# Pacing the row gathers on the GpSimd queue in the attention stage: a filler memset with its own semaphore between the gathers of one slot

A Trainium2 kernel in raw Bass, reviewed for correctness before it was run.

## The reference

~~~python
import numpy as np
import jax
import jax.numpy as jnp
def _softmax(x, axis=-1):
    return jax.nn.softmax(x, axis=axis)
def _gelu(x):
    return jax.nn.gelu(x, approximate=True)
def _silu(x):
    return jax.nn.silu(x)
def _sigmoid(x):
    return jax.nn.sigmoid(x)
def _layernorm(x, axis=-1, eps=1e-05):
    m = jnp.mean(x, axis=axis, keepdims=True)
    v = jnp.var(x, axis=axis, keepdims=True)
    return (x - m) / jnp.sqrt(v + eps)
def _scatter_add(tgt, idx, src, axis=0):
    return tgt.at[idx].add(src)
def _segment_sum(src, seg, n):
    return jax.ops.segment_sum(src, seg, n)
kernel_name = 'mk_gnn_ffn_d1_gnn_r8_17f448'
def setup_inputs(seed: int=0):
    np.random.seed(seed)
    _w = jnp.asarray
    def _rec_inputs():
        import jax
        import jax.numpy as jnp
        _gk = jax.random.key(seed)
        x = -0.0003713 + 1 * jax.random.normal(jax.random.fold_in(_gk, 1), (6250, 256), jnp.float32)
        _s = jax.random.randint(jax.random.fold_in(_gk, 2), (100000,), 0, 6250, jnp.int32)
        _d = jax.random.randint(jax.random.fold_in(_gk, 3), (100000,), 0, 6250, jnp.int32)
        _loop = jnp.arange(6250, dtype=jnp.int32)
        src = jnp.concatenate([_s, _d, _loop])
        dst = jnp.concatenate([_d, _s, _loop])
        _o = jnp.argsort(dst, stable=True)
        src = src[_o]
        dst = dst[_o]
        edge_attr_64 = 0.000189758 + 1.00013 * jax.random.normal(jax.random.fold_in(_gk, 11), (206250, 64), jnp.float32)
        return (x, src, dst, edge_attr_64)
    x, src, dst, edge_attr_64 = _rec_inputs()
    def _L0_gnn_setup():
        import jax, jax.numpy as jnp
        import numpy as np
        N, E, HID, HEADS, EDIM = (6250, 100000, 256, 8, 64)
        C = HID // HEADS
        def _layernorm(x, g, b, eps=1e-05):
            mu = jnp.mean(x, axis=-1, keepdims=True)
            var = jnp.var(x, axis=-1, keepdims=True)
            return (x - mu) * jax.lax.rsqrt(var + eps) * g + b
        def _transformer_conv(x, edge_index, edge_attr, Wq, bq, Wk, bk, Wv, bv, We, Wskip, bskip, Wbeta):
            n = x.shape[0]
            src, dst = (edge_index[0], edge_index[1])
            q = (x @ Wq.T + bq).reshape(n, HEADS, C)
            k = (x @ Wk.T + bk).reshape(n, HEADS, C)
            v = (x @ Wv.T + bv).reshape(n, HEADS, C)
            e = (edge_attr @ We.T).reshape(-1, HEADS, C)
            k_e = k[src] + e
            v_e = v[src] + e
            alpha = jnp.sum(q[dst] * k_e, axis=-1) / np.sqrt(C)
            amax = jax.ops.segment_max(alpha, dst, num_segments=n)
            amax = jnp.where(jnp.isfinite(amax), amax, 0.0)
            ex = jnp.exp(alpha - amax[dst])
            denom = jax.ops.segment_sum(ex, dst, num_segments=n)
            alpha = ex / (denom[dst] + 1e-16)
            out = jax.ops.segment_sum(v_e * alpha[..., None], dst, num_segments=n)
            out = out.reshape(n, HEADS * C)
            x_r = x @ Wskip.T + bskip
            beta = jax.nn.sigmoid(jnp.concatenate([out, x_r, out - x_r], axis=-1) @ Wbeta.T)
            return beta * x_r + (1.0 - beta) * out
        key = jax.random.key(seed)
        ks = jax.random.split(key, 20)
        s_in = 1.0 / np.sqrt(HID)
        s_e = 1.0 / np.sqrt(EDIM)
        s_ff = 1.0 / np.sqrt(4 * HID)
        s_b = 1.0 / np.sqrt(3 * HID)
        return {'x': jax.random.normal(ks[0], (N, HID), jnp.float32), 'edge_index': jax.random.randint(ks[1], (2, E), 0, N, jnp.int32), 'edge_attr': jax.random.normal(ks[2], (E, EDIM), jnp.float32), 'Wq': jax.random.uniform(ks[3], (HID, HID), jnp.float32, -s_in, s_in), 'bq': jnp.zeros((HID,), jnp.float32), 'Wk': jax.random.uniform(ks[4], (HID, HID), jnp.float32, -s_in, s_in), 'bk': jnp.zeros((HID,), jnp.float32), 'Wv': jax.random.uniform(ks[5], (HID, HID), jnp.float32, -s_in, s_in), 'bv': jnp.zeros((HID,), jnp.float32), 'We': jax.random.uniform(ks[6], (HID, EDIM), jnp.float32, -s_e, s_e), 'Wskip': jax.random.uniform(ks[7], (HID, HID), jnp.float32, -s_in, s_in), 'bskip': jnp.zeros((HID,), jnp.float32), 'Wbeta': jax.random.uniform(ks[8], (1, 3 * HID), jnp.float32, -s_b, s_b), 'ln1_g': jnp.ones((HID,), jnp.float32), 'ln1_b': jnp.zeros((HID,), jnp.float32), 'ln2_g': jnp.ones((HID,), jnp.float32), 'ln2_b': jnp.zeros((HID,), jnp.float32), 'W1': jax.random.uniform(ks[9], (4 * HID, HID), jnp.float32, -s_in, s_in), 'b1': jnp.zeros((4 * HID,), jnp.float32), 'W2': jax.random.uniform(ks[10], (HID, 4 * HID), jnp.float32, -s_ff, s_ff), 'b2': jnp.zeros((HID,), jnp.float32)}
    _L0_gnn_all = _L0_gnn_setup()
    _L0_gnn_in = {k: v for k, v in _L0_gnn_all.items() if k in ('Wq', 'bq', 'Wk', 'bk', 'Wv', 'bv', 'We', 'Wskip', 'bskip', 'Wbeta', 'ln1_g', 'ln1_b', 'ln2_g', 'ln2_b', 'W1', 'b1', 'W2', 'b2')}
    del _L0_gnn_all
    def _L0_ffn_setup():
        import jax, jax.numpy as jnp
        import numpy as np
        B, A = (512, 8)
        IN, OUT = (256, 256)
        SH1, SH2 = (256, 128)
        EH1, EH2 = (128, 64)
        E, TOPK = (4, 2)
        def _shared_mlp(x, W1, b1, W2, b2, W3, b3):
            h = jax.nn.relu(x @ W1 + b1)
            h = jax.nn.relu(h @ W2 + b2)
            return h @ W3 + b3
        def _experts_mlp(x, eW1, eb1, eW2, eb2, eW3, eb3):
            h = jax.nn.relu(jnp.einsum('baf,efh->ebah', x, eW1) + eb1[:, None, None, :])
            h = jax.nn.relu(jnp.einsum('ebah,ehg->ebag', h, eW2) + eb2[:, None, None, :])
            o = jnp.einsum('ebag,ego->ebao', h, eW3) + eb3[:, None, None, :]
            return jnp.moveaxis(o, 0, -1)
        key = jax.random.key(seed)
        ks = jax.random.split(key, 16)
        s = 0.05
        return {'x': jax.random.normal(ks[0], (B, A, IN), jnp.float32), 'sW1': jax.random.normal(ks[1], (IN, SH1), jnp.float32) * s, 'sb1': jnp.zeros((SH1,), jnp.float32), 'sW2': jax.random.normal(ks[2], (SH1, SH2), jnp.float32) * s, 'sb2': jnp.zeros((SH2,), jnp.float32), 'sW3': jax.random.normal(ks[3], (SH2, OUT), jnp.float32) * s, 'sb3': jnp.zeros((OUT,), jnp.float32), 'eW1': jax.random.normal(ks[4], (E, IN, EH1), jnp.float32) * s, 'eb1': jnp.zeros((E, EH1), jnp.float32), 'eW2': jax.random.normal(ks[5], (E, EH1, EH2), jnp.float32) * s, 'eb2': jnp.zeros((E, EH2), jnp.float32), 'eW3': jax.random.normal(ks[6], (E, EH2, OUT), jnp.float32) * s, 'eb3': jnp.zeros((E, OUT), jnp.float32), 'gW': jax.random.normal(ks[7], (IN, E), jnp.float32) * s, 'gb': jnp.zeros((E,), jnp.float32)}
    _L0_ffn_all = _L0_ffn_setup()
    _L0_ffn_in = {k: v for k, v in _L0_ffn_all.items() if k in ('sW1', 'sb1', 'sW2', 'sb2', 'sW3', 'sb3', 'eW1', 'eb1', 'eW2', 'eb2', 'eW3', 'eb3', 'gW', 'gb')}
    del _L0_ffn_all
    return {'x': x, 'src': src, 'dst': dst, 'edge_attr_64': edge_attr_64, 'L0_gnn_Wq': _L0_gnn_in['Wq'], 'L0_gnn_bq': _L0_gnn_in['bq'], 'L0_gnn_Wk': _L0_gnn_in['Wk'], 'L0_gnn_bk': _L0_gnn_in['bk'], 'L0_gnn_Wv': _L0_gnn_in['Wv'], 'L0_gnn_bv': _L0_gnn_in['bv'], 'L0_gnn_We': _L0_gnn_in['We'], 'L0_gnn_Wskip': _L0_gnn_in['Wskip'], 'L0_gnn_bskip': _L0_gnn_in['bskip'], 'L0_gnn_Wbeta': _L0_gnn_in['Wbeta'], 'L0_gnn_ln1_g': _L0_gnn_in['ln1_g'], 'L0_gnn_ln1_b': _L0_gnn_in['ln1_b'], 'L0_gnn_ln2_g': _L0_gnn_in['ln2_g'], 'L0_gnn_ln2_b': _L0_gnn_in['ln2_b'], 'L0_gnn_W1': _L0_gnn_in['W1'], 'L0_gnn_b1': _L0_gnn_in['b1'], 'L0_gnn_W2': _L0_gnn_in['W2'], 'L0_gnn_b2': _L0_gnn_in['b2'], 'L0_ffn_sW1': _L0_ffn_in['sW1'], 'L0_ffn_sb1': _L0_ffn_in['sb1'], 'L0_ffn_sW2': _L0_ffn_in['sW2'], 'L0_ffn_sb2': _L0_ffn_in['sb2'], 'L0_ffn_sW3': _L0_ffn_in['sW3'], 'L0_ffn_sb3': _L0_ffn_in['sb3'], 'L0_ffn_eW1': _L0_ffn_in['eW1'], 'L0_ffn_eb1': _L0_ffn_in['eb1'], 'L0_ffn_eW2': _L0_ffn_in['eW2'], 'L0_ffn_eb2': _L0_ffn_in['eb2'], 'L0_ffn_eW3': _L0_ffn_in['eW3'], 'L0_ffn_eb3': _L0_ffn_in['eb3'], 'L0_ffn_gW': _L0_ffn_in['gW'], 'L0_ffn_gb': _L0_ffn_in['gb']}
def reference(x, src, dst, edge_attr_64, L0_gnn_Wq, L0_gnn_bq, L0_gnn_Wk, L0_gnn_bk, L0_gnn_Wv, L0_gnn_bv, L0_gnn_We, L0_gnn_Wskip, L0_gnn_bskip, L0_gnn_Wbeta, L0_gnn_ln1_g, L0_gnn_ln1_b, L0_gnn_ln2_g, L0_gnn_ln2_b, L0_gnn_W1, L0_gnn_b1, L0_gnn_W2, L0_gnn_b2, L0_ffn_sW1, L0_ffn_sb1, L0_ffn_sW2, L0_ffn_sb2, L0_ffn_sW3, L0_ffn_sb3, L0_ffn_eW1, L0_ffn_eb1, L0_ffn_eW2, L0_ffn_eb2, L0_ffn_eW3, L0_ffn_eb3, L0_ffn_gW, L0_ffn_gb):
    import jax
    import jax.numpy as jnp
    def _L0_gnn_ref(x, edge_index, edge_attr, Wq, bq, Wk, bk, Wv, bv, We, Wskip, bskip, Wbeta, ln1_g, ln1_b, ln2_g, ln2_b, W1, b1, W2, b2):
        import jax, jax.numpy as jnp
        import numpy as np
        N, E, HID, HEADS, EDIM = (6250, 100000, 256, 8, 64)
        C = HID // HEADS
        def _layernorm(x, g, b, eps=1e-05):
            mu = jnp.mean(x, axis=-1, keepdims=True)
            var = jnp.var(x, axis=-1, keepdims=True)
            return (x - mu) * jax.lax.rsqrt(var + eps) * g + b
        def _transformer_conv(x, edge_index, edge_attr, Wq, bq, Wk, bk, Wv, bv, We, Wskip, bskip, Wbeta):
            n = x.shape[0]
            src, dst = (edge_index[0], edge_index[1])
            q = (x @ Wq.T + bq).reshape(n, HEADS, C)
            k = (x @ Wk.T + bk).reshape(n, HEADS, C)
            v = (x @ Wv.T + bv).reshape(n, HEADS, C)
            e = (edge_attr @ We.T).reshape(-1, HEADS, C)
            k_e = k[src] + e
            v_e = v[src] + e
            alpha = jnp.sum(q[dst] * k_e, axis=-1) / np.sqrt(C)
            amax = jax.ops.segment_max(alpha, dst, num_segments=n)
            amax = jnp.where(jnp.isfinite(amax), amax, 0.0)
            ex = jnp.exp(alpha - amax[dst])
            denom = jax.ops.segment_sum(ex, dst, num_segments=n)
            alpha = ex / (denom[dst] + 1e-16)
            out = jax.ops.segment_sum(v_e * alpha[..., None], dst, num_segments=n)
            out = out.reshape(n, HEADS * C)
            x_r = x @ Wskip.T + bskip
            beta = jax.nn.sigmoid(jnp.concatenate([out, x_r, out - x_r], axis=-1) @ Wbeta.T)
            return beta * x_r + (1.0 - beta) * out
        h = _transformer_conv(x, edge_index, edge_attr, Wq, bq, Wk, bk, Wv, bv, We, Wskip, bskip, Wbeta)
        x = _layernorm(x + h, ln1_g, ln1_b)
        h = jax.nn.gelu(x @ W1.T + b1, approximate=False) @ W2.T + b2
        return _layernorm(x + h, ln2_g, ln2_b)
    def _L0_ffn_ref(x, sW1, sb1, sW2, sb2, sW3, sb3, eW1, eb1, eW2, eb2, eW3, eb3, gW, gb):
        import jax, jax.numpy as jnp
        import numpy as np
        B, A = (512, 8)
        IN, OUT = (256, 256)
        SH1, SH2 = (256, 128)
        EH1, EH2 = (128, 64)
        E, TOPK = (4, 2)
        def _shared_mlp(x, W1, b1, W2, b2, W3, b3):
            h = jax.nn.relu(x @ W1 + b1)
            h = jax.nn.relu(h @ W2 + b2)
            return h @ W3 + b3
        def _experts_mlp(x, eW1, eb1, eW2, eb2, eW3, eb3):
            h = jax.nn.relu(jnp.einsum('baf,efh->ebah', x, eW1) + eb1[:, None, None, :])
            h = jax.nn.relu(jnp.einsum('ebah,ehg->ebag', h, eW2) + eb2[:, None, None, :])
            o = jnp.einsum('ebag,ego->ebao', h, eW3) + eb3[:, None, None, :]
            return jnp.moveaxis(o, 0, -1)
        all_out = _experts_mlp(x, eW1, eb1, eW2, eb2, eW3, eb3)
        shared = _shared_mlp(x, sW1, sb1, sW2, sb2, sW3, sb3)
        gates = jax.nn.softmax(x @ gW + gb, axis=-1)
        topv, topi = jax.lax.top_k(gates, TOPK)
        topw = jax.nn.softmax(topv, axis=-1)
        sel = jnp.take_along_axis(all_out, topi[:, :, None, :], axis=-1)
        gated = jnp.sum(sel * topw[:, :, None, :], axis=-1)
        return shared + gated
    edge_index = jnp.stack([src, dst])
    x = x + _L0_gnn_ref(_layernorm(x, axis=-1), edge_index, edge_attr_64, L0_gnn_Wq, L0_gnn_bq, L0_gnn_Wk, L0_gnn_bk, L0_gnn_Wv, L0_gnn_bv, L0_gnn_We, L0_gnn_Wskip, L0_gnn_bskip, L0_gnn_Wbeta, L0_gnn_ln1_g, L0_gnn_ln1_b, L0_gnn_ln2_g, L0_gnn_ln2_b, L0_gnn_W1, L0_gnn_b1, L0_gnn_W2, L0_gnn_b2)
    x = x + _L0_ffn_ref(_layernorm(x, axis=-1)[None], L0_ffn_sW1, L0_ffn_sb1, L0_ffn_sW2, L0_ffn_sb2, L0_ffn_sW3, L0_ffn_sb3, L0_ffn_eW1, L0_ffn_eb1, L0_ffn_eW2, L0_ffn_eb2, L0_ffn_eW3, L0_ffn_eb3, L0_ffn_gW, L0_ffn_gb)[0]
    return x
_drawn_inputs = setup_inputs
def setup_inputs(seed=0):
    import zlib
    import numpy as np
    out = dict(_drawn_inputs(seed))
    spreads = {'L0_gnn_bq': (0.0, 0.8),
     'L0_gnn_bk': (0.0, 2.0),
     'L0_gnn_bv': (0.0, 0.276),
     'L0_gnn_bskip': (0.0, 0.317),
     'L0_gnn_ln1_g': (1.0, 0.2),
     'L0_gnn_ln1_b': (0.0, 0.1),
     'L0_gnn_ln2_g': (1.0, 0.2),
     'L0_gnn_ln2_b': (0.0, 0.1),
     'L0_gnn_b1': (0.0, 0.463),
     'L0_gnn_b2': (0.0, 0.1),
     'L0_ffn_sb1': (0.0, 0.772),
     'L0_ffn_sb2': (0.0, 0.373),
     'L0_ffn_sb3': (0.0, 0.1),
     'L0_ffn_eb1': (0.0, 2.0),
     'L0_ffn_eb2': (0.0, 0.8),
     'L0_ffn_eb3': (0.0, 0.1),
     'L0_ffn_gb': (0.0, 0.687)}
    factors = {'L0_gnn_Wk': 3.831}
    for name, (base, spread) in spreads.items():
        noise = np.random.default_rng([zlib.crc32(name.encode()), seed]).standard_normal(out[name].shape)
        drawn = base * np.exp(spread * noise) if base else spread * noise
        out[name] = jnp.asarray(drawn.astype(out[name].dtype))
    for name, factor in factors.items():
        out[name] = (out[name] * factor).astype(out[name].dtype)
    return out
~~~

## The kernel before

This version passed the check below.

Parts that the change does not touch are left out, as marked.

~~~python
from contextlib import ExitStack
import numpy as np
import concourse.bass as bass
from concourse import mybir
F32 = mybir.dt.float32
I32 = mybir.dt.int32
U32 = mybir.dt.uint32
ALU = mybir.AluOpType
ACT = mybir.ActivationFunctionType
AX = mybir.AxisListType
P = 128
BIG = 1.0e30
FLOOR = 1.0e29
LN_EPS = 1e-5
def mean_and_var(dve, ch, stats, mean, var, n):
    ch.step(dve.tensor_tensor(mean[:, :], stats[:, :, 1], stats[:, :, 4], ALU.subtract))
    ch.step(dve.tensor_tensor(var[:, :], mean[:, :], mean[:, :], ALU.mult))
    ch.step(dve.scalar_tensor_tensor(out=var[:, :], in0=var[:, :], scalar=n / 4.0, in1=stats[:, :, 2], op0=ALU.mult, op1=ALU.add))
    ch.step(dve.tensor_tensor(var[:, :], var[:, :], stats[:, :, 5], ALU.add))
    ch.step(dve.tensor_scalar(var[:, :], var[:, :], 1.0 / n, None, ALU.mult))
    ch.step(dve.tensor_tensor(mean[:, :], stats[:, :, 1], stats[:, :, 4], ALU.add))
    ch.step(dve.tensor_scalar(mean[:, :], mean[:, :], 0.5, None, ALU.mult))
def build(nc, a, out):
    N = out.shape[0]
    D = a["x"].shape[1]
    NP = a["x"].shape[0]
    NB = NP // P
    H = 8
    C = D // H
    DE = a["edge_attr"].shape[1]
    GN = P // H
    GB = P // GN
    NG = NB * GB
    T = a["tiles"]
    CH = T * P
    E = a["edges"]
    NCH = a["dst"].shape[0] // P
    KD = D // P
    CW = C + 1
    SCALE = 1.0 / float(np.sqrt(C))
    SLOTS = 4
    W7 = 7 if NB % 7 == 0 else 1
    N7 = NB // W7
    HID = a["W1T"].shape[1]
    KH = HID // P
    NE = a["gW"].shape[1]
    EH2 = a["eW2"].shape[2]
    ON = GN // 2
    NO = 2 * NG
    OW = CH // 2
    TO = T // 2
    HP = P // 2
    SW = OW + HP
    KB = SW // P
    HR = P // C
    assert T == 5 and KB * P == SW and DE == HP
    KV = 2 * D
    FP = KV + DE
    ZW = D + DE
    K3 = DE + GN
    BC = -(-(NO + 1) // P)
    SKIP = float(1 << 17)
    assert NP <= SKIP / 2
    xn_d = nc.dram_tensor("xn_rows", [NP, D], F32, kind="Internal").ap()
    kv_d = nc.dram_tensor("kv_rows", [NP, KV], F32, kind="Internal").ap()
    q_d = nc.dram_tensor("q_cols", [KD, P, NP + P], F32, kind="Internal").ap()
    src_d = nc.dram_tensor("src_front", [HP + a["src"].shape[0]], I32, kind="Internal").ap()
    bk_d = nc.dram_tensor("bk_row", [D], F32, kind="Internal").ap()
    bound_d = nc.dram_tensor("bounds", [BC * P], I32, kind="Internal").ap()
# ... lines 70 to 75 left out
    def sem(name):
        return top.enter_context(nc.semaphore(name))
# ... lines 78 to 84 left out
    with top:
        def sbt(stack, name, shape, dt=F32):
            return stack.enter_context(nc.sbuf_tensor(name, shape, dt))
        def pst(stack, name, shape, dt=F32):
            return stack.enter_context(nc.psum_tensor(name, shape, dt))
        ident = sbt(top, "ident", [P, P])
        U = sbt(top, "U", [P, NB, H * CW])
# ... lines 92 to 95 left out
        with mid:
# ... lines 97 to 105 left out
            with ExitStack() as s1:
# ... lines 107 to 156 left out
                WKT = 2
                with nc.Block() as block:
# ... lines 159 to 207 left out
                    def _(pool):
# ... lines 209 to 256 left out
                        chp.step(pool.tensor_scalar(posb[:, :], posb[:, :], 0.5, SKIP, ALU.add, ALU.mult))
                        pool.sem_inc(sel_ready, 1)
                        pool.wait_ge(rows_gathered, 16 * BC)
                        for i in range(N7):
# ... lines 261 to 264 left out
                    def _(dve):
# ... lines 266 to 284 left out
                        ch.step(dve.tensor_copy(rowi[:, :], cnt[:, :]))
                        dve.sem_inc(rowi_ready, 1)
                        dve.wait_ge(tiles_seen, NB)
                        mean_and_var(dve, ch, stats, mean, var, D)
                        dve.sem_inc(stats_done, 1)
                        def normalize(i):
                            if i >= 2:
# ... lines 292 to 314 left out
                        dve.tensor_copy(starti[:, :], cnt[:, :]).then_inc(start_ready, 1)
                        dve.wait_ge(bias_landed, 32)
                        for i in range(N7):
                            rows_out(i)
                            if i + 2 < N7:
                                normalize(i + 2)
                            if i == 0:
                                dve.wait_ge(bounds_landed, 32)
                                ch.step(dve.tensor_copy(srowf[:, :], srow[:, :]))
                                ch.step(dve.tensor_sub(lens[:, :], srowf[:, 1:NO + 1], srowf[:, 0:NO]))
                                ch.step(dve.tensor_reduce(mlen[:, :], lens[:, :], AX.X, ALU.max))
                                ch.step(dve.tensor_scalar(passes[:, :], mlen[:, :], 1.0, None, ALU.max))
                                ch.step(dve.tensor_scalar(offs[:, 0:NO], srowf[:, 0:NO], float(E), None, ALU.min))
                                ch.step(dve.tensor_copy(browf[:, :], brow[:, :]))
                                ch.step(dve.tensor_sub(lenb[:, 0:NO], browf[:, 1:NO + 1], browf[:, 0:NO]))
                                ch.step(dve.tensor_scalar(lenb[:, 0:NO], lenb[:, 0:NO], SKIP, None, ALU.mult))
                    @block.scalar
                    def _(act):
                        ch = Chain(act, "act1")
                        act.wait_ge(wv_landed, 16)
                        for f in range(KD):
                            act.wait_ge(tp_filled, f + 1)
                            act.activation(Wkv[:, f, 0:D], tp[f % 2][:, 0:D], ACT.Copy).then_inc(tp_emptied, 1)
                        act.wait_ge(stats_done, 1)
                        act.activation(lnv[:, :], var[:, :], ACT.Ln, bias=epsc[:, 0:1]).then_inc(rstd_done, 1)
                        act.wait_ge(rstd_done, 1)
                        act.activation(rstd[:, :], lnv[:, :], ACT.Exp, scale=-0.5).then_inc(rstd_done, 1)
                        ch.step(act.mul(bqs[:, :], bq[:, :], SCALE))
                        def transposed(i, j):
                            n = WKT + i * W7 + j
                            act.wait_ge(tp_filled, n + 1)
                            act.activation(xT[i % 2][:, :, j * P:(j + 1) * P], tp[n % 2][:, 0:KD * P].rearrange(
                                "p (k n) -> p k n", n=P), ACT.Copy).then_inc(tp_emptied, 1)
                        for j in range(W7):
                            transposed(0, j)
                        for i in range(N7):
                            if i >= 2:
                                act.wait_ge(q_stored[i % 2], 16 * (i // 2 + (i % 2 == 0)))
                            for n, (h0, w) in enumerate(q_steps):
                                for c in range(KD):
                                    k = i * Q7 + n * KD + c
                                    act.wait_ge(q_filled, k + 1)
                                    act.activation(qs[i % 2][:, c, h0 * P:(h0 + w) * P], pq[k % 2][:, 0:w * P],
                                                   ACT.Identity, bias=bqs[:, c:c + 1], scale=SCALE).then_inc(q_emptied, 1)
                            if i + 1 < N7:
                                for j in range(W7):
                                    transposed(i + 1, j)
                    @block.tensor
                    def _(pe):
                        pe.wait_ge(consts_ready, 2)
                        pe.wait_ge(wq_landed, 48)
                        for f in range(KD):
                            for o in range(KD):
                                t = pe.transpose(tp[f % 2][:, o * P:(o + 1) * P], Wk[:, o, f * P:(f + 1) * P], ident[:, :])
                            t.then_inc(tp_filled, 1)
                        def transpose_rows(i, j):
                            n = WKT + i * W7 + j
                            pe.wait_ge(xn_ready, i * W7 + j + 1)
                            pe.wait_ge(tp_emptied, n - 1)
                            for c in range(KD):
                                t = pe.transpose(tp[n % 2][:, c * P:(c + 1) * P], xs[i % 2][:, j, c * P:(c + 1) * P], ident[:, :])
                            t.then_inc(tp_filled, 1)
                        def project_rows(i, j):
                            n = i * W7 + j
                            if n >= 3:
                                pe.wait_ge(kv_emptied, n - 2)
                            for f in range(KD):
                                m = pe.matmul(pkv[n % 3][:, :], xT[i % 2][:, f, j * P:(j + 1) * P], Wkv[:, f, :],
                                              start=(f == 0), stop=(f == KD - 1))
                            m.then_inc(kv_filled, 1)
                        for j in range(W7):
                            transpose_rows(0, j)
                        for i in range(N7):
                            for n, (h0, w) in enumerate(q_steps):
                                pe.wait_ge(tp_emptied, WKT + i * W7 + h0 + w)
                                for c in range(KD):
                                    k = i * Q7 + n * KD + c
                                    if k >= 2:
                                        pe.wait_ge(q_emptied, k - 1)
                                    for f in range(KD):
                                        m = pe.matmul(pq[k % 2][:, 0:w * P], WqT[:, f, c * P:(c + 1) * P],
                                                      xT[i % 2][:, f, h0 * P:(h0 + w) * P], start=(f == 0), stop=(f == KD - 1))
                                    m.then_inc(q_filled, 1)
                            for j in range(W7):
                                project_rows(i, j)
                                if i + 1 < N7:
                                    transpose_rows(i + 1, j)
            with ExitStack() as s2:
                F = [sbt(s2, f"F{i}", [P, T, FP]) for i in range(SLOTS)]
                F3 = [sbt(s2, f"F3{i}", [P, CH]) for i in range(SLOTS)]
                srci = [sbt(s2, f"srci{i}", [P, 2 * KB], I32) for i in range(GB)]
                srcg = [sbt(s2, f"srcg{i}", [P, 2 * KB], I32) for i in range(GB)]
                FT = [sbt(s2, f"FT{i}", [P, KD, CH]) for i in range(2)]
                qb = [sbt(s2, f"qb{i}", [P, KD, HP]) for i in range(2)]
                qh = [sbt(s2, f"qh{i}", [P, KD, HP // ON, KD, C]) for i in range(2)]
                Pw = sbt(s2, "Pw", [P, SW])
                PT = sbt(s2, "PT", [P, KB, P])
                Zs = sbt(s2, "Zs", [P, ZW])
                outT = sbt(s2, "outT", [P, KD, 2, HP])
                zeaT = sbt(s2, "zeaT", [P, HR, 2, HP])
                nM = sbt(s2, "nM", [P, NB, GB])
                nMo = sbt(s2, "nMo", [P, GB])
                nMn = sbt(s2, "nMn", [P, GB])
                nmx = sbt(s2, "nmx", [P, GB])
                dM = sbt(s2, "dM", [P, GB])
                corr = sbt(s2, "corr", [P, GB])
                lsum = sbt(s2, "lsum", [P, GB])
                cdiag = sbt(s2, "cdiag", [P, GB, GN])
                ldiag = sbt(s2, "ldiag", [P, GB, GN])
                We = sbt(s2, "We", [P, KD, DE])
                Utmp = sbt(s2, "Utmp", [P, H, CW])
                ring = [pst(s2, f"ring{i}", [P, 4 * P]) for i in range(2)]
                pS = pst(s2, "pS", [P, 4 * P])
                pPT = pst(s2, "pPT", [P, 4 * P])
                pZ = pst(s2, "pZ", [P, 4 * P])
                pZv = pst(s2, "pZv", [P, 4 * P])
                pZe = pst(s2, "pZe", [P, 4 * P])
                pM = pst(s2, "pM", [P, 4 * P])
                HB = GB // 2
                PAIRS = [(t, min(t + 2, T)) for t in range(0, T, 2)]
                RB = len(PAIRS) * GB
                RING0 = 2 * len(PAIRS)
                assert RB % 2 == 0 and GB == 2 * SLOTS and len(PAIRS) == KB
                we_landed = sem("we_landed")
                qb_landed = [sem(f"qb_landed{i}") for i in range(2)]
                qh_ready = [sem(f"qh_ready{i}") for i in range(2)]
                idx_landed = [sem(f"idx_landed{i}") for i in range(GB)]
                f3_landed = [sem(f"f3_landed{i}") for i in range(SLOTS)]
                gathered = [sem(f"gathered{i}") for i in range(SLOTS)]
                IDX, F3N, AHEAD = 32, 64, 6
                slot_free, idx_ready = sem("slot_free"), sem("idx_ready")
                ea_filled, ea_emptied, ea_turns = sem("ea_filled"), sem("ea_emptied"), sem("ea_turns")
                load_turns, gather_turns = sem("load_turns"), sem("gather_turns")
                neq_done, pass_ready = sem("neq_done"), sem("pass_ready")
                ring_filled, ring_emptied = sem("ring_filled"), sem("ring_emptied")
                g3_filled, g3_emptied = sem("g3_filled"), sem("g3_emptied")
                s_done, max_done, p_done = sem("s_done"), sem("max_done"), sem("p_done")
                pt_filled, pt_emptied = sem("pt_filled"), sem("pt_emptied")
                z_out, zt_filled, copied = sem("z_out"), sem("zt_filled"), sem("copied")
                dM_done, corr_done, cdiag_done, proj_done, merged = (
                    sem("dM_done"), sem("corr_done"), sem("cdiag_done"), sem("proj_done"), sem("merged"))
                blank, cut = sem("blank"), sem("cut")
                def long_loop(eng):
                    longest = eng.value_load(passes[0:1, 0:1], min_val=1, max_val=E)
                    return longest, eng.Fori(0, longest, OW)
                def blocks_done(eng, longest):
                    return eng.snap(((longest + (OW - 1)) // OW) * NB)
                with nc.Block() as block:
                    @block.sync
                    def _(sp):
                        src_t = src_d[HP:]
                        def load_indices(oa, ob, j):
                            s, done = srci[j % GB], idx_landed[j % GB]
                            sp.dma_start(s[:, 0:KB], src_t[bass.ds(oa, KB * P)].rearrange("(t p) -> p t", p=P)).then_inc(done, 16)
                            sp.dma_start(s[:, KB:2 * KB], src_d[bass.ds(ob, KB * P)].rearrange("(t p) -> p t", p=P)).then_inc(done, 16)
                        def load_edges(oa, ob, j):
                            s = j % SLOTS
                            for o, at in enumerate((oa, ob)):
                                cols = slice(o * OW, (o + 1) * OW)
                                sp.dma_start(F3[s][DE:K3, cols].bitcast(I32), a["dst"][bass.ds(at, OW)].partition_broadcast(GN)
                                             ).then_inc(f3_landed[s], 16)
                                sp.dma_start(F3[s][0:DE, cols], a["edge_attrT"][:, bass.ds(at, OW)]).then_inc(f3_landed[s], 16)
                        def load_q(half, first):
                            sp.dma_start(qb[half][:, :, :], q_v[:, :, bass.ds(first, HP)]).then_inc(qb_landed[half], 16)
                        def starts(first, n):
                            _, at = nc.values_load_multi_w_load_instructions(
                                offs[0:1, bass.ds(first, n)], engines=[mybir.EngineType.SP], min_val=0, max_val=E,
                                skip_runtime_bounds_check_because="clamped to E by the vector engine")
                            return at
                        at = starts(0, 2 * AHEAD)
                        for j in range(AHEAD):
                            load_indices(at[2 * j], at[2 * j + 1], j)
                        for i in range(2):
                            load_q(i, i * HP)
                        sp.dma_start(We[:, :, :], a["W3"].rearrange("(k p) f -> p k f", p=P)[:, :, 0:DE]).then_inc(we_landed, 16)
                        for j in range(2):
                            load_edges(at[2 * j], at[2 * j + 1], j)
                        longest, loop = long_loop(sp)
                        with loop as e0:
                            ps = e0 // OW
                            sp.wait_ge(pass_ready, ps + 1)
                            sp.sem_inc(load_turns, 1)
                            with sp.Fori(0, NB) as b:
                                it = sp.snap(ps * NB + b)
                                for j in range(GB):
                                    if j % HB == 0:
                                        at = starts(b * (2 * GB) + 2 * (j + 2), 2 * (HB + AHEAD - 2))
                                        sp.wait_ge(qh_ready[j // HB], it * KD + KD)
                                        sp.sem_inc(load_turns, 1)
                                        load_q(j // HB, (b + 1) * P + (j // HB) * HP)
                                    k = 2 * (j % HB)
                                    sp.wait_ge(slot_free, it * GB + (j + 3))
                                    sp.sem_inc(load_turns, 1)
                                    load_edges(at[k], at[k + 1], j + 2)
                                    k += 2 * (AHEAD - 2)
                                    load_indices(at[k], at[k + 1], j + AHEAD)
                            done = sp.snap(ps * NB + NB)
                            sp.wait_ge(idx_landed[AHEAD - 1], done * IDX + IDX)
                            sp.sem_inc(load_turns, 1)
                    @block.gpsimd
                    def _(pool):
                        def gather(j):
                            s = j % SLOTS
                            for t in range(T):
                                col = t if t < KB else t + 1
                                pool.indirect_dma_start(
                                    out=F[s][:, t, 0:KV], out_offset=None, in_=kv_d,
                                    in_offset=bass.IndirectOffsetOnAxis(ap=srcg[j % GB][:, col:col + 1], axis=0),
                                    bounds_check=NP - 1, oob_is_err=False,
                                ).then_inc(gathered[s], 16)
                        pool.wait_ge(blank, 12)
                        for j in range(2):
                            pool.wait_ge(idx_ready, j + 1)
                            gather(j)
                        longest, loop = long_loop(pool)
                        with loop as e0:
                            ps = e0 // OW
                            with pool.Fori(0, NB) as b:
                                it = pool.snap(ps * NB + b)
                                for j in range(GB):
                                    pool.wait_ge(slot_free, it * GB + (j + 3))
                                    pool.sem_inc(gather_turns, 1)
                                    pool.wait_ge(idx_ready, it * GB + (j + 3))
                                    pool.sem_inc(gather_turns, 1)
                                    gather(j + 2)
                    @block.vector
                    def _(dve):
                        ch = Chain(dve, "dve2")
                        dve.sem_inc(slot_free, SLOTS)
                        for o in range(2):
                            dve.memset(pS[o * HP:(o + 1) * HP, (1 - o) * OW:(1 - o) * OW + HP], -BIG).then_inc(blank, 1)
                        dve.memset(pZv[:, :], 0.0).then_inc(blank, 1)
                        for s in range(SLOTS):
                            dve.memset(F[s][:, :, 0:KV], 0.0).then_inc(blank, 1)
                        dve.memset(pZe[0:DE, :], 0.0).then_inc(blank, 1)
                        dve.memset(outT[:, :, :, :], 0.0).then_inc(blank, 1)
                        dve.memset(zeaT[:, :, :, :], 0.0).then_inc(blank, 1)
                        for i in range(2):
                            dve.memset(qh[i][:, :, :, :, :], 0.0).then_inc(blank, 1)
                        ch.step(dve.memset(cdiag[:, :, :], 0.0))
                        ch.step(dve.memset(ldiag[:, :, :], 0.0))
                        dve.sem_inc(cdiag_done, 1)
                        ch.step(dve.memset(nM[:, :, :], FLOOR))
                        ch.step(dve.tensor_scalar(offs[:, NO:NO + 2 * GB], offs[:, 0:2 * GB], float(OW), float(E), ALU.add, ALU.min))
                        ch.step(dve.tensor_scalar(lenb[:, NO:NO + 2 * GB], lenb[:, 0:2 * GB], -OW * SKIP, None, ALU.add))
                        dve.sem_inc(pass_ready, 1)
                        dve.wait_ge(blank, 12)
                        def join_indices(j, first, value):
                            dve.wait_ge(idx_landed[j], value)
                            for o in range(2):
                                w = slice(o * KB, (o + 1) * KB)
                                dve.scalar_tensor_tensor(out=srcg[j][:, w], in0=posb[:, w], scalar=lenb[:, first(o)], in1=srci[j][:, w],
                                                         op0=ALU.subtract, op1=ALU.max).then_inc(cut, 1)
                            cuts[0] += 2
                            dve.wait_ge(cut, cuts[1] + cuts[0])
                            dve.tensor_copy(srcg[j][HP:P, KB - 1:KB], srcg[j][HP:P, KB:KB + 1]).then_inc(idx_ready, 1)
                        cuts = [0, 0]
                        for j in range(AHEAD - 1):
                            join_indices(j, lambda o: slice(2 * j + o, 2 * j + o + 1), IDX)
                        CUT0 = cuts[0]
                        def neq(j, c, value):
                            dve.wait_ge(f3_landed[j], value)
                            dve.tensor_scalar(F3[j][DE:K3, :], F3[j][DE:K3, :].bitcast(I32), nid[DE:K3, c], None,
                                              ALU.not_equal).then_inc(neq_done, 1)
                        def maximum(j, value):
                            dve.wait_ge(s_done, value)
                            ch.step(dve.tensor_reduce(nmx[:, j:j + 1], pS[:, 0:SW], AX.X, ALU.max, negate=True))
                            dve.tensor_tensor(nMn[:, j:j + 1], nmx[:, j:j + 1], nMo[:, j:j + 1], ALU.min).then_inc(max_done, 1)
                        def pt_out(value):
                            dve.wait_ge(pt_filled, value)
                            dve.tensor_copy(PT[:, :, :], pPT[:, 0:SW].rearrange("p (t r) -> p t r", r=P)).then_inc(pt_emptied, 1)
                        def spread(half, value):
                            dve.wait_ge(qb_landed[half], value)
                            for c in range(KD):
                                dve.tensor_tensor(
                                    qh[half][:, c, :, c, :].rearrange("p x (h n) -> p x h n", n=ON),
                                    qb[half][:, c, :].rearrange("p (x n) -> p x n", n=ON)[:, :, None, :].to_broadcast([P, HP // ON, HR, ON]),
                                    hmask[:, None, :, None].to_broadcast([P, HP // ON, HR, ON]), ALU.mult).then_inc(qh_ready[half], 1)
                        def halves_out(half, value):
                            dve.wait_ge(zt_filled, value)
                            for h in range(HR):
                                rows = slice(h * C, (h + 1) * C)
                                dve.tensor_copy(outT[rows, :, half, :].rearrange("p c (x n) -> p c x n", n=ON),
                                                pZv[rows, :].rearrange("p (x c h n) -> p c x h n", c=KD, h=HR, n=ON)[:, :, :, h, :])
                            for c in range(KD):
                                m = dve.tensor_copy(zeaT[c * DE:(c + 1) * DE, :, half, :].rearrange("p h (x n) -> p x h n", n=ON),
                                                    pZe[0:DE, :].rearrange("p (x c h n) -> p c x h n", c=KD, h=HR, n=ON)[:, c, :, :, :])
                            m.then_inc(copied, 1)
                        def merge(block, value):
                            dve.wait_ge(proj_done, value)
                            Ub = U[:, block, :].rearrange("p a (h c) -> p (a h) c", c=CW)
                            ch.step(dve.tensor_tensor(Utmp[:, :, :], Ub,
                                                      pM[:, H * CW:H * CW + H][:, :, None].to_broadcast([P, H, CW]), ALU.mult))
                            ch.step(dve.tensor_tensor(Ub, Utmp[:, :, :],
                                                      pM[:, 0:H * CW].rearrange("p (h c) -> p h c", c=CW), ALU.add))
                            dve.sem_inc(merged, 1)
                        def diagonal(dst, col):
                            return dve.tensor_tensor(dst[:, :, :], col[:, :, None].to_broadcast([P, GB, GN]),
                                                     seln[:, None, :].to_broadcast([P, GB, GN]), ALU.mult)
                        for i in range(2):
                            spread(i, 16)
                        ch.step(dve.tensor_copy(nMo[:, :], nM[:, 0, :]))
                        for j in range(2):
                            neq(j, slice(j, j + 1), F3N)
                        maximum(0, 1)
                        pt_out(1)
                        base = ch.n
                        BATCH = GB + 5
                        longest, loop = long_loop(dve)
                        with loop as e0:
                            ps = e0 // OW
                            pbase = ps * (NB * BATCH + 4)
                            with dve.Fori(0, NB) as b:
                                it = dve.snap(ps * NB + b)
                                cut_i = dve.snap(it * (2 * GB))
                                nb = dve.snap((b + 1) % NB)
                                pb = dve.snap((b + (NB - 1)) % NB)
                                ch.base, ch.n = dve.snap(pbase + b * BATCH + base), 0
                                for j in range(GB):
                                    neq((j + 2) % SLOTS, bass.ds(b * GB + (j + 2), 1), it * (2 * F3N) + F3N * ((j + 2) // SLOTS + 1))
                                    if j == GB - 1:
# ... lines 636 to 662 left out
                            ch.step(dve.tensor_scalar(lenb[:, NO:NO + 2 * GB], lenb[:, 0:2 * GB], -OW * SKIP, None, ALU.add))
                            dve.sem_inc(pass_ready, 1)
                        it = blocks_done(dve, longest)
                        ch = Chain(dve, "dve2e")
# ... lines 667 to 669 left out
                    def _(act):
# ... lines 671 to 684 left out
                        def g3_out(half, value):
                            act.wait_ge(g3_filled, value)
                            act.activation(G3[half][0:DE, :, :, :].rearrange("p x c r -> p c x r"),
                                           pM[0:DE, :].rearrange("p (c x r) -> p c x r", c=KD, r=C), ACT.Copy
                                           ).then_inc(g3_emptied, 1)
                        act.sem_inc(z_out, 1)
                        g3_out(0, 1)
                        n = 0
# ... lines 693 to 720 left out
                    def _(pe):
# ... lines 722 to 765 left out
                        def project():
# ... lines 767 to 775 left out
                            pe.matmul(pM[:, H * CW:H * CW + H], cdiag[:, :, :].rearrange("p g n -> p (g n)"), selh[:, :],
                                      start=False, stop=True).then_inc(proj_done, 1)
                        pe.sem_inc(zt_filled, 1)
                        pe.wait_ge(we_landed, 16)
                        pe.wait_ge(qh_ready[0], KD)
# ... lines 781 to 798 left out
                        with loop as e0:
                            ps = e0 // OW
                            with pe.Fori(0, NB) as b:
                                it = pe.snap(ps * NB + b)
                                rb = pe.snap(it * RB + RING0)
                                for j in range(GB):
# ... lines 805 to 837 left out
                                    if j in (1, 2, 5):
                                        pe.sem_inc(ea_turns, 1)
                                    ea_rows((j + 1) % SLOTS)
                                    pe.wait_ge(p_done, it * GB + (j + 2))
# ... lines 842 to 851 left out
        with ExitStack() as s3:
            W = W7
# ... lines 854 to 903 left out
            NATS = 3
# ... lines 905 to 909 left out
            NPT = len(parts)
            assert NPT <= 2
            HIDN = NPT * (KH + KD + 1 + 2 * NE)
            NATN = W * (3 + NE)
# ... lines 914 to 924 left out
            with nc.Block() as block:
# ... lines 926 to 967 left out
                def _(pool):
                    pool.memset(tri[:, :, :], 1.0).then_inc(consts3, 1)
                    pool.wait_ge(consts3, 1)
                    pool.affine_select(out=tri[:, :, :], in_=tri[:, :, :], compare_op=ALU.is_ge, fill=0.0, base=-1,
                                       pattern=[[1, NE], [-1, NE]], channel_multiplier=0).then_inc(consts3, 1)
                    pool.sem_inc(out_free, 1)
                    if N7 > 1:
                        with pool.Fori(0, N7 - 1) as i:
                            pool.wait_ge(out_ready, i + 1)
                            pool.sem_inc(store_turns, 1)
                            pool.dma_start(out[bass.ds(i * W * P, W * P), :].rearrange("(j p) d -> p j d", p=P), accb[:, :, :]
                                           ).then_inc(out_stored, 16)
                            pool.wait_ge(out_stored, i * 16 + 16)
                            pool.sem_inc(out_free, 1)
                    pool.wait_ge(out_ready, N7)
                    r0 = (N7 - 1) * W * P
# ... lines 984 to 992 left out
                def _(dve):
                    ch = Chain(dve, "dve3")
                    dve.sem_inc(nat_emptied, 1)
                    dve.memset(eps3[:, :], LN_EPS).then_inc(rows_set, 1)
                    dve.memset(e2[EH2:EH2 + 1, :, :], 1.0).then_inc(rows_set, 1)
# ... lines 998 to 1002 left out
                    with dve.Fori(0, N7) as i:
# ... lines 1004 to 1008 left out
                        def layernorm(dst, src, t0, t1):
# ... lines 1010 to 1012 left out
                            mean_and_var(dve, ch, st3[:, t0:t1, :], mn3[:, t0:t1], vr3[:, t0:t1], D)
                            dve.sem_inc(var_ready, 1)
                            lns[0] += 1
                            dve.wait_ge(rstd_ready, i * (6 * NPT) + 2 * lns[0])
# ... lines 1017 to 1020 left out
                        def after_attention(p, t0, t1):
# ... lines 1022 to 1034 left out
                            if p == NPT - 1:
                                dve.sem_inc(xn_used, 1)
                            ch.step(layernorm(db, tb, t0, t1))
                            ch.step(dve.tensor_tensor(db[:, tt, :], db[:, tt, :], wide(lnp[:, 0, :], w), ALU.mult))
# ... lines 1039 to 1041 left out
                        def after_ffn(p, t0, t1):
# ... lines 1043 to 1053 left out
                            if p == NPT - 1:
                                dve.sem_inc(x_used, 1)
                            layernorm(yb, tb, t0, t1).then_inc(m_ready, 1)
                            dve.wait_ge(m_ready, i * NPT + (p + 1))
# ... lines 1058 to 1120 left out
                        dve.wait_ge(nat_emptied, nat_i + (NATN + 1))
                        dve.sem_inc(out_ready, 1)
                        assert ch.n == DVE3 * NPT + DVE3_STEP, ch.n
                @block.scalar
                def _(act):
                    act.sem_inc(tr_emptied, 1)
                    act.sem_inc(hid_emptied, 1)
                    act.wait_ge(rows_set, 2)
                    with act.Fori(0, N7) as i:
# ... lines 1130 to 1272 left out
def kernel(**inputs):
# ... lines 1274 to 1276 left out
    N, D = g["x"].shape
    E, DE = g["edge_attr_64"].shape
    NP = -(-N // P) * P
    tiles = -(-int(E * 16 * 1.1) // (N * P))
    CH = tiles * P
    EP = -(-(E + CH) // P) * P
# ... lines 1283 to 1310 left out
    for name, v in arrays.items():
        maps[f"in_{name}"] = np.ascontiguousarray(v)
        aps[name] = nc.dram_tensor(f"in_{name}", v.shape, mybir.dt.from_np(v.dtype), kind="ExternalInput").ap()
    aps["tiles"], aps["edges"] = tiles, E
    out = nc.dram_tensor("out_dram", (N, D), F32, kind="ExternalOutput").ap()
# ... lines 1316 to 1320 left out
~~~

## The change

The attention stage fetches five tiles of key/value rows per edge slot with indirect DMAs issued back to back from the GpSimd queue. This version spaces them out: before every gather but the first of a slot, GpSimd clears a small scratch tile, waits for that memset to finish, and only then issues the next gather. Other DMA traffic, such as the edge and index loads, can then slip in between the gathers. The data moved and the results stay the same.

~~~diff
--- before.py
+++ after.py
@@ -407,8 +407,9 @@
                 FT = [sbt(s2, f"FT{i}", [P, KD, CH]) for i in range(2)]
                 qb = [sbt(s2, f"qb{i}", [P, KD, HP]) for i in range(2)]
                 qh = [sbt(s2, f"qh{i}", [P, KD, HP // ON, KD, C]) for i in range(2)]
                 Pw = sbt(s2, "Pw", [P, SW])
+                pause = sbt(s2, "pause", [P, 256])
                 PT = sbt(s2, "PT", [P, KB, P])
                 Zs = sbt(s2, "Zs", [P, ZW])
                 outT = sbt(s2, "outT", [P, KD, 2, HP])
                 zeaT = sbt(s2, "zeaT", [P, HR, 2, HP])
@@ -441,8 +442,9 @@
                 idx_landed = [sem(f"idx_landed{i}") for i in range(GB)]
                 f3_landed = [sem(f"f3_landed{i}") for i in range(SLOTS)]
                 gathered = [sem(f"gathered{i}") for i in range(SLOTS)]
                 IDX, F3N, AHEAD = 32, 64, 6
+                paused = sem("paused")
                 slot_free, idx_ready = sem("slot_free"), sem("idx_ready")
                 ea_filled, ea_emptied, ea_turns = sem("ea_filled"), sem("ea_emptied"), sem("ea_turns")
                 load_turns, gather_turns = sem("load_turns"), sem("gather_turns")
                 neq_done, pass_ready = sem("neq_done"), sem("pass_ready")
@@ -512,11 +514,15 @@
                             sp.wait_ge(idx_landed[AHEAD - 1], done * IDX + IDX)
                             sp.sem_inc(load_turns, 1)
                     @block.gpsimd
                     def _(pool):
-                        def gather(j):
+                        def gather(j, before):
                             s = j % SLOTS
                             for t in range(T):
+                                if t:
+                                    pool.memset(pause[:, :], 0.0).then_inc(paused, 1)
+                                    pool.wait_ge(paused, before + t)
+                                    pool.sem_inc(gather_turns, 1)
                                 col = t if t < KB else t + 1
                                 pool.indirect_dma_start(
                                     out=F[s][:, t, 0:KV], out_offset=None, in_=kv_d,
                                     in_offset=bass.IndirectOffsetOnAxis(ap=srcg[j % GB][:, col:col + 1], axis=0),
@@ -524,9 +530,9 @@
                                 ).then_inc(gathered[s], 16)
                         pool.wait_ge(blank, 12)
                         for j in range(2):
                             pool.wait_ge(idx_ready, j + 1)
-                            gather(j)
+                            gather(j, j * (T - 1))
                         longest, loop = long_loop(pool)
                         with loop as e0:
                             ps = e0 // OW
                             with pool.Fori(0, NB) as b:
@@ -535,9 +541,9 @@
                                     pool.wait_ge(slot_free, it * GB + (j + 3))
                                     pool.sem_inc(gather_turns, 1)
                                     pool.wait_ge(idx_ready, it * GB + (j + 3))
                                     pool.sem_inc(gather_turns, 1)
-                                    gather(j + 2)
+                                    gather(j + 2, it * (GB * (T - 1)) + (j + 2) * (T - 1))
                     @block.vector
                     def _(dve):
                         ch = Chain(dve, "dve2")
                         dve.sem_inc(slot_free, SLOTS)
~~~

## The check

The check is the build for the chip, then a run in the instruction-level simulator with its race detector on. The run must end, and the outputs must be finite and agree with the reference within bounds. The ways it can end:

A. it passes
B. a data race: two accesses to the same memory (SBUF, PSUM or DRAM) that nothing orders, a PSUM bank conflict among them
C. a semaphore race: a wait that different increments can meet, or an increment or clear that is not ordered with a wait and can change what the wait sees
D. deadlock or hang: instructions wait on each other for ever, whether the build finds the cycle, the simulator stops, or the run times out
E. NaN or inf turns up in an output or on the way
F. wrong values: finite, but they differ from the reference by more than the check allows
G. a read of memory that was never written or still holds another tile's data, or an access out of bounds
H. the build refuses the kernel: no space, an operand or instruction that the hardware rules do not allow, or a check of the builder such as low-precision accumulation
I. the chip stops the program with an error

## The review, before the run

The change touches one new SBUF tile (`pause`), one new semaphore (`paused`), extra increments of `gather_turns`, and the issue timing of the gathers.

**Counts on `paused`.** This is the place that deserves the least trust, because a wrong base would either hang or stop pausing.
- The sizes are T = 5, H = 8, GN = 16, GB = 8, NB = 49. Each `gather` makes T-1 = 4 increments.
- The prologue calls `gather(j, j * (T - 1))`. It waits for 1..4 at j = 0 and for 5..8 at j = 1.
- The loop base is `it * (GB * (T - 1)) + (j + 2) * (T - 1)`, which is 32·it + 4j + 8. At it = 0, j = 0 the waits are 9..12. At j = 7 the base is 36 and the waits are 37..40.
- At it = 1, j = 0 the base is 40, so the sequence continues without a gap. Since `it = ps * NB + b`, it also continues over a second pass.
- The value ends at 8 + 1568 = 1576 per single pass. `gathered[s]`, at 80 per use, already climbs higher.
- Every wait equals the exact number of increments issued so far, so it can neither hang nor be met early.

**Semaphore ordering.** Only GpSimd memsets increment `paused`, and only GpSimd waits on it. The next memset is not issued until the previous wait passes, so no two increments are outstanding together. `gather_turns` gets more increments. No shown code waits on it; it appears after a register-valued wait and before a DMA, the same form as `load_turns` and `store_turns`. The new code keeps that form.

**Races on `pause`.** Each write is followed by `pool.wait_ge(paused, before + t)`, so consecutive memsets are ordered even across GpSimd's cores. The last memset of one gather is also waited for before the first of the next. Nobody reads the tile, so there is no uninitialised read. Its bytes were used in stage 1 and are used again in stage 3. The block boundaries separate those uses, as for the neighbouring tiles that moved by 1 KiB.

**Gather buffers.** `F[s]` is still protected by `slot_free` before the first gather of the slot. `srcg` is protected by `idx_ready`. Each gather still adds 16 to `gathered[s]`, five per slot, so consumers see the same totals. Later issue only delays them. The column choice `t if t < KB else t + 1` and the bounds check are unchanged.

**Deadlock.** The new waits depend only on GpSimd's own preceding memset, which needs no other engine. `before` needs only `it`, already a snapped value on this engine. Both call sites pass the second argument.

**Space.** The stage-2 tiles sum to about 87 KiB per partition with `pause`: F takes 45 KiB, F3 and FT 10 KiB each, qh 8 KiB. `U` adds about 51 KiB and the index rows a few more. Even with allowance for hidden tiles, this stays under the roughly 208 KiB that the Trainium skill's SBUF page gives as usable. No PSUM is added.

**Semaphore supply.** All semaphores live in `top`. Stage 2 holds about 50 of them, and the three stages together look like roughly 130, well below the 256 that the skill's guide lists. One more should fit.

**Instruction legality.** A GpSimd memset of an fp32 SBUF tile on 128 partitions is ordinary; `tri` is set the same way. The loop gains 32 register-valued waits on GpSimd. The vector engine's loop already uses many such expressions, so register pressure is not a new kind of risk.

**Numerics and run time.** No operand of any computation changes. About 1,576 small memsets per pass add under a millisecond of simulated time.

The remaining doubt is in the omitted lines: a hidden wait on `gather_turns`, or a stage-1 buffer whose in-flight access is exposed by the 1 KiB shift. Neither is suggested by the code shown.

A 0.92, B 0.02, C 0.015, D 0.015, E 0.003, F 0.007, G 0.005, H 0.012, I 0.003

Forecast: A

## The result

The version passed the check. It also gave the right result on a Trainium2 chip.

## An earlier try

An earlier version of this change failed with a data race:

~~~text
RaceCondition: Single-core race (core 0)
WRITE(pause) without proper synchronization with prior op WRITE(pause) which is Pool instruction #117, but this WRITE is only synchronized with Pool instructions through #115.
Prior Instruction I-1854 :  PL Memset out=[dt.float32@pause_set:[[256, 128], [1, 256]]] mode=Const constant=0 
Current Instruction I-1858 :  PL Memset out=[dt.float32@pause_set:[[256, 128], [1, 256]]] mode=Const constant=0 
~~~

From that version to this one:

~~~diff
--- before.py
+++ after.py
@@ -402,18 +402,19 @@
             with ExitStack() as s2:
                 F = [sbt(s2, f"F{i}", [P, T, FP]) for i in range(SLOTS)]
                 F3 = [sbt(s2, f"F3{i}", [P, CH]) for i in range(SLOTS)]
                 srci = [sbt(s2, f"srci{i}", [P, 2 * KB], I32) for i in range(GB)]
                 srcg = [sbt(s2, f"srcg{i}", [P, 2 * KB], I32) for i in range(GB)]
                 FT = [sbt(s2, f"FT{i}", [P, KD, CH]) for i in range(2)]
                 qb = [sbt(s2, f"qb{i}", [P, KD, HP]) for i in range(2)]
                 qh = [sbt(s2, f"qh{i}", [P, KD, HP // ON, KD, C]) for i in range(2)]
                 Pw = sbt(s2, "Pw", [P, SW])
+                pause = sbt(s2, "pause", [P, 256])
                 PT = sbt(s2, "PT", [P, KB, P])
                 Zs = sbt(s2, "Zs", [P, ZW])
                 outT = sbt(s2, "outT", [P, KD, 2, HP])
                 zeaT = sbt(s2, "zeaT", [P, HR, 2, HP])
                 nM = sbt(s2, "nM", [P, NB, GB])
                 nMo = sbt(s2, "nMo", [P, GB])
                 nMn = sbt(s2, "nMn", [P, GB])
                 nmx = sbt(s2, "nmx", [P, GB])
                 dM = sbt(s2, "dM", [P, GB])
@@ -432,23 +433,23 @@
                 pM = pst(s2, "pM", [P, 4 * P])
                 HB = GB // 2
                 PAIRS = [(t, min(t + 2, T)) for t in range(0, T, 2)]
                 RB = len(PAIRS) * GB
                 RING0 = 2 * len(PAIRS)
                 assert RB % 2 == 0 and GB == 2 * SLOTS and len(PAIRS) == KB
                 we_landed = sem("we_landed")
                 qb_landed = [sem(f"qb_landed{i}") for i in range(2)]
                 qh_ready = [sem(f"qh_ready{i}") for i in range(2)]
-                pause = sbt(s2, "pause", [P, 256])
                 idx_landed = [sem(f"idx_landed{i}") for i in range(GB)]
                 f3_landed = [sem(f"f3_landed{i}") for i in range(SLOTS)]
                 gathered = [sem(f"gathered{i}") for i in range(SLOTS)]
                 IDX, F3N, AHEAD = 32, 64, 6
+                paused = sem("paused")
                 slot_free, idx_ready = sem("slot_free"), sem("idx_ready")
                 ea_filled, ea_emptied, ea_turns = sem("ea_filled"), sem("ea_emptied"), sem("ea_turns")
                 load_turns, gather_turns = sem("load_turns"), sem("gather_turns")
                 neq_done, pass_ready = sem("neq_done"), sem("pass_ready")
                 ring_filled, ring_emptied = sem("ring_filled"), sem("ring_emptied")
                 g3_filled, g3_emptied = sem("g3_filled"), sem("g3_emptied")
                 s_done, max_done, p_done = sem("s_done"), sem("max_done"), sem("p_done")
                 pt_filled, pt_emptied = sem("pt_filled"), sem("pt_emptied")
                 z_out, zt_filled, copied = sem("z_out"), sem("zt_filled"), sem("copied")
@@ -508,44 +509,46 @@
                                     sp.sem_inc(load_turns, 1)
                                     load_edges(at[k], at[k + 1], j + 2)
                                     k += 2 * (AHEAD - 2)
                                     load_indices(at[k], at[k + 1], j + AHEAD)
                             done = sp.snap(ps * NB + NB)
                             sp.wait_ge(idx_landed[AHEAD - 1], done * IDX + IDX)
                             sp.sem_inc(load_turns, 1)
                     @block.gpsimd
                     def _(pool):
-                        def gather(j):
+                        def gather(j, before):
                             s = j % SLOTS
                             for t in range(T):
                                 if t:
-                                    pool.memset(pause[:, :], 0.0)
+                                    pool.memset(pause[:, :], 0.0).then_inc(paused, 1)
+                                    pool.wait_ge(paused, before + t)
+                                    pool.sem_inc(gather_turns, 1)
                                 col = t if t < KB else t + 1
                                 pool.indirect_dma_start(
                                     out=F[s][:, t, 0:KV], out_offset=None, in_=kv_d,
                                     in_offset=bass.IndirectOffsetOnAxis(ap=srcg[j % GB][:, col:col + 1], axis=0),
                                     bounds_check=NP - 1, oob_is_err=False,
                                 ).then_inc(gathered[s], 16)
                         pool.wait_ge(blank, 12)
                         for j in range(2):
                             pool.wait_ge(idx_ready, j + 1)
-                            gather(j)
+                            gather(j, j * (T - 1))
                         longest, loop = long_loop(pool)
                         with loop as e0:
                             ps = e0 // OW
                             with pool.Fori(0, NB) as b:
                                 it = pool.snap(ps * NB + b)
                                 for j in range(GB):
                                     pool.wait_ge(slot_free, it * GB + (j + 3))
                                     pool.sem_inc(gather_turns, 1)
                                     pool.wait_ge(idx_ready, it * GB + (j + 3))
                                     pool.sem_inc(gather_turns, 1)
-                                    gather(j + 2)
+                                    gather(j + 2, it * (GB * (T - 1)) + (j + 2) * (T - 1))
                     @block.vector
                     def _(dve):
                         ch = Chain(dve, "dve2")
                         dve.sem_inc(slot_free, SLOTS)
                         for o in range(2):
                             dve.memset(pS[o * HP:(o + 1) * HP, (1 - o) * OW:(1 - o) * OW + HP], -BIG).then_inc(blank, 1)
                         dve.memset(pZv[:, :], 0.0).then_inc(blank, 1)
                         for s in range(SLOTS):
                             dve.memset(F[s][:, :, 0:KV], 0.0).then_inc(blank, 1)
~~~

## Why

The change adds one writer, one buffer and one semaphore, all on the GpSimd queue. It rests on three things: successive writes to `pause` are ordered, the wait values follow the increments exactly, and the gathers keep their old protection.

**Writes to `pause`.** The earlier try decides this point. There the line was the bare `pool.memset(pause[:, :], 0.0)`, and the race detector stopped with "WRITE(pause) without proper synchronization with prior op WRITE(pause)". Both instructions it printed are GpSimd memsets of the same tile. Program order on one engine was not accepted as order. The gather between two memsets did not order them: nothing there waits for the first memset to complete.

This version writes `pool.memset(pause[:, :], 0.0).then_inc(paused, 1)` and then `pool.wait_ge(paused, before + t)`. The memset cannot be followed by another until its own completion has been counted. The last memset of one `gather` call is waited for in that call, so the first memset of the next call is ordered as well. Nothing reads the tile.

**The wait values.** With T = 5 and GB = 8, a `gather` call makes T - 1 = 4 increments.
- The prologue passes `j * (T - 1)`, which gives waits 1 to 4 and then 5 to 8.
- In the loop, `it * (GB * (T - 1)) + (j + 2) * (T - 1)` is 32·it + 4j + 8. At `it` = 0 the waits run from 9 to 40, and at `it` = 1 they begin at 41.
- `it = pool.snap(ps * NB + b)` carries the count into a later pass.

So each wait asks for exactly the number of increments issued so far.

A base too low would let the waits pass early. With `j` in place of `j + 2`, the first loop waits would ask for 1 to 4 when the prologue has already brought the count to 8. They would pass at once and leave the memsets unordered, as in the earlier try (not run). A base too high would hang: with `GB * T` in place of `GB * (T - 1)`, the first wait at `it` = 1 would ask for 49 when only 41 increments had been issued (not run).

**Deadlock.** Each new wait comes after its own memset in the same queue, and that memset needs no other engine. The wait therefore adds no edge to a cycle between engines.

**The gathers.** `pool.wait_ge(slot_free, ...)` and `pool.wait_ge(idx_ready, ...)` still stand before the first gather of a slot in the loop. Each gather still ends in `.then_inc(gathered[s], 16)`, five per slot, so consumers see the same totals later in time. Source, destination columns and bounds check are unchanged, which leaves the numbers alone.

**What the evidence does not settle.** The earlier try differs from this version in the increment, the wait and the added `pool.sem_inc(gather_turns, 1)` together, and in where `pause` is allocated. The message fits the missing increment and wait; whether the extra `gather_turns` step is also needed is not shown. Nor do the runs show how many passes the loop over `longest` made, so the carry into a second pass rests on the arithmetic. Nothing shown measures whether the spacing lets other DMA traffic through sooner.

## On a chip

The version gave the right result on a Trainium2 chip, so correctness there was seen in that run. The GPSIMD Engine Reference of the Trainium skill says that consecutive Pool instructions are not a barrier between the eight cores, and asks for a wait on the completion semaphore where one reads partitions that a different core wrote. Here two memsets write the same partitions and nobody reads them, so the page does not show that the earlier try would go wrong on a chip; the evidence against it is the race detector's message. Any effect of the pacing on speed is open, since nothing shown times it.

## The review in hindsight

The forecast was right. The deciding step was the line that each write "is followed by `pool.wait_ge(paused, before + t)`, so consecutive memsets are ordered even across GpSimd's cores", together with the note that the last memset of one gather is waited for before the next. That is the point at which the earlier try failed.

The count on `paused` was worked through the prologue, the ends of the first trip and the start of the second, which closes both the hang and the wait met too early. The review named the wait base as the place deserving least trust. The earlier try shows that the order between the filler writes was the risk that actually came true, but a base too low would break that same order, and the review checked both, so the ranking cost nothing.

## What to carry to other kernels

A filler instruction that writes a scratch tile is still a write: when it repeats, check that each write is ordered after the previous one, on the same engine too and even if nobody reads the tile. The earlier try failed the race detector on exactly this, and a wait on the memset's own semaphore was part of the version that passed.
When an engine waits for its own increments and the wait value is built from loop counters, count the increments through the prologue, the last step of one trip and the first step of the next, and check that the wait equals the number issued so far.
